# A change to a kernel

A Trainium2 kernel in Tile for eight cores. Each change is traced through the code before it is run; then its result is given, and at the end why.

## The inputs

From the reference program:

~~~python
kernel_name = 'mk_adj_ffn_d1_adj_r2_bdda69'
~~~

The reference program's inputs, by name, type and shape, before any split over the cores:

~~~text
x: bfloat16 [8192, 128]
adj: bfloat16 [8192, 8192]
L0_gnn_gcn_w: bfloat16 [128, 128]
L0_gnn_gcn_b: bfloat16 [128]
L0_gnn_ln_g: bfloat16 [128]
L0_gnn_ln_b: bfloat16 [128]
L0_gnn_w_in: bfloat16 [128, 512]
L0_gnn_conv_w: bfloat16 [256, 4]
L0_gnn_conv_b: bfloat16 [256]
L0_gnn_w_xp: bfloat16 [256, 40]
L0_gnn_w_dt: bfloat16 [8, 256]
L0_gnn_b_dt: bfloat16 [256]
L0_gnn_A_log: bfloat16 [256, 16]
L0_gnn_D_skip: bfloat16 [256]
L0_gnn_w_out: bfloat16 [256, 128]
L0_ffn_W_ih: bfloat16 [512, 128]
L0_ffn_W_hh: bfloat16 [512, 128]
L0_ffn_b_ih: bfloat16 [512]
L0_ffn_b_hh: bfloat16 [512]
L0_ffn_W_lin: bfloat16 [2, 128]
L0_ffn_b_lin: bfloat16 [2]
L0_ffn_fw_att: bfloat16 [1, 128]
L0_ffn_bw_att: bfloat16 [1, 128]
~~~

## The kernel

This version passes the check below. Lines that stand in the diff are not repeated here, as marked.

~~~python
import numpy as np
import concourse.bass as bass
from concourse import masks, mybir
A = mybir.ActivationFunctionType
O = mybir.AluOpType
BF = mybir.dt.bfloat16
F32 = mybir.dt.float32
G8 = [list(range(8))]
# ... lines 9 to 16 stand in the diff
    def __init__(self, tc, ins, outs):
        self.tc, self.nc, self.ins, self.out = tc, tc.nc, ins, outs[0]
    def load_x(self, wp):
        nc = self.nc
# ... lines 21 to 36 stand in the diff
        f = lambda k: ins["L0_ffn_" + k]
        def get(q, name, shape, src, dtype=BF):
            t = wp.tile(shape, dtype, name=name)
            q.dma_start(out=t[:] if len(src.shape) == len(shape) else t[:].rearrange("p a b -> p (a b)"), in_=src)
            return t
        sy, po = nc.sync, nc.gpsimd
# ... lines 43 to 50 stand in the diff
        sy.dma_start(out=R[2:4], in_=g("D_skip").rearrange("(m p) -> m p", p=P))
        sy.dma_start(out=R[4:5], in_=f("fw_att")[:, :])
        sy.dma_start(out=R[5:6], in_=f("bw_att")[:, :])
        sy.dma_start(out=R[6:8], in_=f("W_lin")[:, :])
        flat = g("A_log").rearrange("c n -> (c n)")
        for m in range(2):
            sy.dma_start(
                out=R[8 + 2 * m : 10 + 2 * m],
                in_=flat[bass.ds(self.pid * 256 + m * 2048, 256)].rearrange("(h l) -> h l", h=2),
            )
        self.w_in = get(sy, "w_in", [P, 512], g("w_in")[:, :])
        self.cw = get(
            sy, "cw", [P, 256, 4], g("conv_w")[:, :].rearrange("c k -> (c k)").unsqueeze(0).to_broadcast([P, 1024])
        )
        self.w_xp = get(po, "w_xp", [P, 2, 40], g("w_xp").rearrange("(m p) k -> p m k", p=P))
        self.w_dt = get(po, "w_dt", [8, 256], g("w_dt")[:, :])
        self.conv_row = get(po, "conv_row", [1, 256], row(g("conv_b")[:]))
        self.dt_row = get(po, "dt_row", [1, 256], row(g("b_dt")[:]))
        oh = np.zeros((32, 4, 8, 16), np.float32)
        for t in range(4):
            for c in range(8):
                oh[8 * t + c, t, c, :] = 1.0
        tab = nc.inline_tensor(oh.reshape(32, 512), name="oh_tab")
        self.oh = get(po, "oh", [32, 4, P], tab[:, :])
        tab = nc.inline_tensor(
            np.ascontiguousarray(oh.reshape(32, 4, 128).transpose(2, 1, 0)).reshape(128, 128), name="ohT_tab"
        )
        self.ohT = get(po, "ohT", [P, 4, 32], tab[:, :])
        self.w_out = get(po, "w_out", [P, 2, P], g("w_out").rearrange("(m p) d -> p m d", p=P))
        self.wih = get(po, "wih", [P, 4, P], f("W_ih").rearrange("(g p) d -> p g d", p=P))
        self.whh = get(po, "whh", [P, 4, P], f("W_hh").rearrange("(g p) d -> p g d", p=P))
        self.lb2 = wp.tile([2, 512], BF, name="lb2")
        po.dma_start(out=self.lb2[0:1], in_=row(f("b_ih")[:]))
        po.dma_start(out=self.lb2[1:2], in_=row(f("b_hh")[:]))
        self.blin = get(po, "blin", [P, 2], row(f("b_lin")[:]).to_broadcast([P, 2]))
        n = np.arange(32)
        before = (n[None, None, :] < (np.arange(4)[None, :] * 8 + np.arange(8)[:, None])[:, :, None]).astype(np.float32)
        tab = nc.inline_tensor(before.reshape(8, 128), name="before_tab")
        self.before = get(po, "before", [P, 4, 32], tab[bass.ds(self.pid, 1), :].to_broadcast([P, P]), F32)
    def prep_vectors(self, wp, pp):
        nc = self.nc
        ps = pp.tile([P, 8, P], BF, name="tp")
        nc.tensor.transpose(ps[:, 0, 0:16], self.rows_in[:], self.ident[0:16, 0:16])
        self.vec = wp.tile([P, 16], F32, name="vec")
        nc.scalar.activation(self.vec[:], ps[:, 0, 0:16], A.Copy)
        place = dict(ln_g=(0, 1), ln_b=(1, 1), D=(2, 2), fw=(4, 1), bw=(5, 1), W0=(6, 1), W1=(7, 1), alog=(8, 4))
        self.v = {k: self.vec[:, a : a + w] for k, (a, w) in place.items()}
    def prep_weights(self, wp, pp):
        nc = self.nc
        w_xp = self.w_xp
        self.wk = wp.tile([P, 4, 256], BF, name="wk")
        nc.vector.tensor_mul(
            self.wk[:],
            self.w_in[:, 0:256].unsqueeze(1).to_broadcast([P, 4, 256]),
            self.cw[:].rearrange("p c k -> p k c"),
        )
        ps = pp.tile([P, 8, P], BF, name="tp")
        for m in range(2):
            nc.tensor.transpose(ps[0:8, m], w_xp[:, m, 0:8], self.ident[:])
# ... lines 110 to 116 stand in the diff
        self.Aneg = wp.tile([P, 4], F32, name="Aneg")
        nc.scalar.activation(self.Aneg[:], self.v["alog"], A.Exp)
        nc.vector.tensor_scalar(self.Aneg[:], self.Aneg[:], -1.0, None, O.mult)
    def prep_lstm(self, wp, pp):
        nc = self.nc
        self.wihT = wp.tile([P, 4, P], BF, name="wihT")
        self.whhT = wp.tile([P, 4, P], BF, name="whhT")
        for src, dst in ((self.wih, self.wihT), (self.whh, self.whhT)):
            ps = pp.tile([P, 8, P], BF, name="tp")
            for k in range(4):
                nc.tensor.transpose(ps[:, k], src[:, GATES[k]], self.ident[:])
            nc.scalar.activation(dst[:], ps[:, 0:4], A.Copy)
        e = nc.gpsimd
        self.ones2 = wp.tile([2, 512], BF, name="ones2")
        e.memset(self.ones2[:], 1.0)
        self.thr = wp.tile([P, 1], F32, name="thr")
        e.tensor_sub(self.thr[:], self.blin[:, 0:1], self.blin[:, 1:2])
        self.fmb = wp.tile([P, 1], F32, name="fmb")
        e.tensor_sub(self.fmb[:], self.v["fw"], self.v["bw"])
        nfw = wp.tile([P, 1], F32, name="nfw")
        e.tensor_scalar(nfw[:], self.v["fw"], -1.0, None, O.mult)
        self.diag = {}
        for key, sc in (("2", 2.0), ("nfw", nfw[:]), ("fmb", self.fmb[:])):
            t = wp.tile([P, P], BF, name="diag" + key)
            e.tensor_scalar(t[:], self.ident[:], sc, None, O.mult)
            self.diag[key] = t
        self.W1c = wp.tile([P, P], BF, name="W1c")
        e.tensor_copy(self.W1c[:], self.v["W1"].to_broadcast([P, P]))
        self.W0c = wp.tile([P, P], BF, name="W0c")
        e.tensor_scalar(self.W0c[:], self.v["W0"].to_broadcast([P, P]), -1.0, None, O.mult)
    def rstd(self, out, var):
        nc = self.nc
        nc.scalar.activation(out, var, A.Ln, bias=self.eps[:])
        nc.scalar.activation(out, out, A.Exp, scale=-0.5)
    def norm_x(self, sp, dst):
        nc, tc = self.nc, self.tc
# ... lines 153 to 170 stand in the diff
            return
        s, j, hf = n // 8, n // 4 % 2, n % 4
        av = self.ins["adj"].rearrange("(s r j p) k -> s j r p k", s=NSEG, r=8, j=2)
        raw = self.pools["adj"].tile([P, 16, P], BF, name="raw")
        self.nc.sync.dma_start(
            out=raw[:].rearrange("p t k -> p (t k)"),
# ... lines 177 to 263 stand in the diff
        zp = pp.tile([P, 512], F32, name="fr")
        for m in range(2):
            nc.tensor.matmul(
                zp[:, m * 256 : m * 256 + 256],
                self.w_in[:, 256 + m * P : 256 + m * P + P],
                hT[:, 4:260],
                start=True,
                stop=True,
            )
        nc.gpsimd.tensor_copy(hT[:, 0:4], edge[:, bass.ds(self.gpid, 1)].rearrange("p o c -> p (o c)"))
        self.last_edge = edge
        yield
        xc = pp.tile([P, 512], F32, name="fr")
        for m in range(2):
            o = xc[:, m * 256 : m * 256 + 256]
# ... lines 279 to 286 stand in the diff
            for k in range(2):
                nc.tensor.matmul(o, self.wc[:, k, m * P : m * P + P], u[:, k], start=k == 0, stop=False)
            nc.tensor.matmul(o, self.dt_row[:, m * P : m * P + P], self.ones_row[:, 0:256], start=False, stop=True)
        bc = pp.tile([P, 512], F32, name="fr")
        for k in range(2):
# ... lines 292 to 301 stand in the diff
        nc.vector.tensor_tensor(dd[:, :, 0], half(sf), half(dp), O.max)
        nc.vector.tensor_mul(dd[:, :, 1], dd[:, :, 0], u[:])
# ... lines 304 to 311 stand in the diff
            for m in range(2):
                n += cc.remote_dma_broadcast_einops(
                    rx[m * 16 : m * 16 + 16], dd[:, m], remote_sem=sem, rearrange="R (S q) v t -> S q v R t"
                )
            n += cc.remote_dma_broadcast_einops(bca[:], bcs[:], remote_sem=sem, repeat="R p t -> S p R t")
            cc.wait_inc(sem, n, acquire=[rx[:], bca[:]])
        for m in range(2):
            nc.vector.scalar_tensor_tensor(
# ... lines 320 to 332 stand in the diff
            rep[key] = sp.tile([P, T], BF, name=key + "rep")
            nc.sync.dma_start(
                out=rep[key][:],
                in_=bca[lo : lo + 16].rearrange("n r t -> n (r t)").unsqueeze(0).to_broadcast([8, 16, T]),
            )
            if key == "B":
                self.load_dtu(s, 0)
        self.reps[s] = (dt, rep)
    def load_dtu(self, s, t):
        rx = self.ready[s][0]
        dtu = self.pools["scan"].tile([P, 2048], BF, name="dtu")
        self.nc.sync.dma_start(
            out=dtu[:],
# ... lines 346 to 394 stand in the diff
                    yp[:, b * 32 : b * 32 + 32], ch[t][:, b * P : b * P + P], self.ohT[:, t], start=t == 0, stop=t == 3
                )
            if b == 7:
# ... lines 398 to 406 stand in the diff
                yT[:].rearrange("p r j c -> p r (j c)"),
                ys[:].rearrange("p r j c -> p r (j c)"),
                remote_sem=sem,
                rearrange="R p S f -> S p R f",
# ... lines 411 to 423 stand in the diff
        y2 = sp.tile([P, 2, 256], BF, name="y2")
        yv = ps[:, 0:4].rearrange("p (m j) t -> p m (j t)", m=2)
        nc.vector.tensor_mul(y2[:], yv, sz[:])
# ... lines 427 to 433 stand in the diff
            xj = x2[:, j * P : j * P + P]
# ... lines 435 to 449 stand in the diff
            for v in range(2):
                nc.tensor.transpose(ps[:, v * 2 + j], both[:, v, j], self.ident[:])
# ... lines 452 to 459 stand in the diff
            cc.wait_inc(sem, n, acquire=[dst])
        yield
    def lstm(self, lp, pp):
        nc, tc = self.nc, self.tc
        G = pp.tile([P, 2, 4, 512], F32, name="G", bufs=1)
        hold = [None, None]
        delta = [None, None]
        bnd = [None, None]
        last_E = [None, None]
        for it in range(NITER):
            E = lp.tile([P, 40, 2], F32, name="E", bufs=2)
            nc.gpsimd.memset(E[:, 0:1], 0.0)
            for hf in range(2):
                two = lambda ap: ap.rearrange("p (s t) -> p s t", s=2)
                for g in range(4):
                    o = two(G[:, hf, g])
                    if it == 0:
                        nc.tensor.matmul(o, self.wihT[:, g], self.xT[:, 2 * hf : 2 * hf + 2, 1], start=True, stop=False)
                        nc.tensor.matmul(
                            G[:, hf, g], self.lb2[:, GATES[g] * P : GATES[g] * P + P], self.ones2[:], start=False, stop=True
                        )
                    else:
                        nc.tensor.matmul(
                            o, self.whhT[:, g], delta[hf][:, :, 0:256], start=False, stop=True, skip_group_check=True
                        )
                io = lp.tile([P, 2, 512], BF, name="io")
                sf = lp.tile([P, 512], F32, name="sf")
                tg = lp.tile([P, 512], BF, name="tg")
                nc.scalar.activation(tg[:], G[:, hf, 3], A.Tanh)
                nc.scalar.activation(io[:], G[:, hf, 0:2], A.Sigmoid)
                nc.scalar.activation(sf[:], G[:, hf, 2], A.Sigmoid)
                nc.vector.tensor_mul(tg[:], tg[:], io[:, 0])
                c = lp.tile([P, 2, 256], F32, name="c")
                for k in range(2):
                    sl = slice(k * 256, k * 256 + 256)
                    init = bnd[hf][:, k, 1:2] if it else 0.0
                    nc.vector.tensor_tensor_scan(c[:, k], sf[:, sl], tg[:, sl], init, O.mult, O.add)
                th = lp.tile([P, 2, 256], BF, name="th")
                nc.scalar.activation(th[:], c[:], A.Tanh)
                H = lp.tile([P, 2, 256], BF, name="H%d" % hf)
                nc.vector.tensor_mul(H[:], th[:], two(io[:, 1]))
                D = lp.tile([P, 2, 257], BF, name="D%d" % hf)
                if it:
                    nc.vector.tensor_sub(D[:, :, 1:257], H[:], hold[hf][:])
                else:
                    nc.vector.tensor_copy(D[:, :, 1:257], H[:])
                hold[hf] = H
                delta[hf] = D
                snd = lp.tile([P, 2, 2], F32, name="snd%d" % hf)
                nc.gpsimd.tensor_copy(snd[:, :, 0:1], H[:, :, 255:256])
                nc.gpsimd.tensor_copy(snd[:, :, 1:2], c[:, :, 255:256])
                dst = E[:, 1 + hf * 16 : 17 + hf * 16].rearrange("p (s r) v -> p s r v", s=2)
                with tc.collective(replica_groups=G8, shared_outs=[dst], sems=1) as cc:
                    (sem,) = cc.sems
                    n = cc.remote_dma_broadcast_einops(dst, snd[:], remote_sem=sem, repeat="R p s v -> S p s R v")
                    cc.wait_inc(sem, n, acquire=[dst])
                old = bnd[hf]
                bnd[hf] = lp.tile([P, 2, 2], F32, name="bnd%d" % hf)
                nc.vector.tensor_copy(
                    bnd[hf][:],
                    E[:, bass.ds(self.vpid + 16 * hf, 16)].rearrange("p (s r) v -> p s r v", s=2)[:, :, 0],
                )
                if it:
                    nc.vector.tensor_sub(D[:, :, 0:1], bnd[hf][:, :, 0:1], old[:, :, 0:1])
                else:
                    nc.vector.tensor_copy(D[:, :, 0:1], bnd[hf][:, :, 0:1])
        self.H = hold
        self.D = delta
    def attention(self, lp, pp):
        nc, tc = self.nc, self.tc
        w = lp.tile([P, 4, 256], BF, name="w", bufs=1)
        inc = lp.tile([P, 4, 256], BF, name="inc", bufs=1)
        tot = lp.tile([P, 4], F32, name="tot", bufs=1)
        one = lp.tile([P, 256], BF, name="one", bufs=1)
        nc.gpsimd.memset(one[:], 1.0)
        for hf in range(2):
            H = self.H[hf]
            ps = pp.tile([P, 2, 256], F32, name="lg", bufs=2)
            nc.tensor.matmul(ps[:], self.W1c[:], H[:], start=True, stop=False)
            nc.tensor.matmul(ps[:], self.W0c[:], H[:], start=False, stop=True)
            nc.vector.scalar_tensor_tensor(w[:, 2 * hf : 2 * hf + 2], ps[:], self.thr[:], H[:], O.is_gt, O.mult)
            for k in range(2):
                s = 2 * hf + k
                nc.vector.tensor_tensor_scan(inc[:, s], one[:], w[:, s], 0.0, O.mult, O.add)
        nc.vector.reduce_sum(tot[:], w[:], axis=mybir.AxisListType.X)
        tots = lp.tile([P, 4, 8], F32, name="tots", bufs=1)
        with tc.collective(replica_groups=G8, shared_outs=[tots[:]], sems=1) as cc:
            (sem,) = cc.sems
            n = cc.remote_dma_broadcast_einops(tots[:], tot[:], remote_sem=sem, repeat="R p s -> S p s R")
            cc.wait_inc(sem, n, acquire=[tots[:]])
        tv = tots[:].rearrange("p s r -> p (s r)")
        m8 = lp.tile([P, 4, 32], F32, name="m8", bufs=1)
        nc.vector.tensor_mul(m8[:], tv.unsqueeze(1).to_broadcast([P, 4, 32]), self.before[:])
        off = lp.tile([P, 4], F32, name="off", bufs=1)
        al = lp.tile([P, 1], F32, name="al", bufs=1)
        nc.vector.reduce_sum(off[:], m8[:], axis=mybir.AxisListType.X)
        nc.vector.reduce_sum(al[:], tv, axis=mybir.AxisListType.X)
        nc.vector.tensor_mul(al[:], al[:], self.v["bw"])
        nc.vector.tensor_scalar(off[:], off[:], self.fmb[:], al[:], O.mult, O.add)
        cb = lp.tile([P, 4, P], BF, name="cb", bufs=1)
        nc.vector.tensor_copy(cb[:], off[:].unsqueeze(2).to_broadcast([P, 4, P]))
        po = pp.tile([P, 4, 2, P], F32, name="po", bufs=1)
        res = lp.tile([P, 4, 2, P], BF, name="res", bufs=1)
        for s in range(4):
            H = self.H[s // 2][:, s % 2]
            for j in range(2):
                for i, (l, r) in enumerate(
                    (
                        (self.xT[:, s, 0], self.ident),
                        (H, self.diag["2"]),
                        (w[:, s], self.diag["nfw"]),
                        (inc[:, s], self.diag["fmb"]),
                    )
                ):
                    nc.tensor.matmul(po[:, s, j], l.rearrange("p (t j) -> p j t", j=2)[:, j], r[:], start=i == 0, stop=False)
                nc.tensor.matmul(po[:, s, j], cb[:, s], self.ident[:], start=False, stop=True)
        nc.vector.tensor_copy(res[:, 0:2], po[:, 0:2])
        nc.scalar.activation(res[:, 2:4], po[:, 2:4], A.Copy)
        fin = lp.tile([P, 4, 8, 2 * P], BF, name="fin", bufs=1)
        with tc.collective(replica_groups=G8, shared_outs=[fin[:]], sems=1) as cc:
            (sem,) = cc.sems
            n = cc.remote_dma_broadcast_einops(
                fin[:], res[:].rearrange("p s j d -> p s (j d)"), remote_sem=sem, repeat="R p s f -> S p s R f"
            )
            cc.wait_inc(sem, n, acquire=[fin[:]])
        nc.sync.dma_start(
# ... lines 586 to 613 stand in the diff
            self.xT = wp.tile([P, NSEG, 2, 256], BF, name="xT")
            self.state = wp.tile([P, 4], F32, name="state")
            with (
                tc.sbuf_pool(name="xn", bufs=1) as xp,
                tc.sbuf_pool(name="adj", bufs=ADJ_BUFS) as ap,
                tc.sbuf_pool(name="adjT", bufs=6) as atp,
                tc.sbuf_pool(name="work", bufs=2) as sp,
                tc.sbuf_pool(name="seg", bufs=3) as seg,
                tc.sbuf_pool(name="scan", bufs=2) as scp,
                tc.tile_pool(name="dram", bufs=2, space=bass.MemoryType.DRAM) as dp,
                tc.psum_pool(name="ps", bufs=2) as pp,
                tc.manual_schedule(),
            ):
                self.pools = dict(adj=ap, adjT=atp, work=sp, seg=seg, scan=scp, dram=dp, psum=pp)
                self.xn = xp.tile([P, 8, 8, P], BF, name="xn")
                self.load_x(wp)
# ... lines 630 to 654 stand in the diff
                with tc.psum_pool(name="ps3", bufs=1) as pp:
                    self.attention(lp, pp)
def kernel(tc, ins, outs):
    Kernel(tc, ins, outs).run()
~~~

## The check

Each version is built for the chip and then run in the instruction-level simulator with its race detector on. The run must end, and the outputs must be finite and agree with the reference within bounds. A version can fail by a data race, a semaphore race, a deadlock, NaN or inf, wrong values, a read of memory that it has not written, or a refusal by the build. The simulator fills memory that was never written with NaN and refuses most reads of bytes that still belong to an earlier tile. Tile gives a tile its slot at its first write; tiles of one tag take their slots in the order in which the code first writes them, while other ready work may be reordered; a deadlock over slots is found when the kernel is built. The race detector takes semaphore waits and drains, with what follows from them, as order. Queue order serves between TensorE's matmuls and transposes, except in the row-tile case below; on another engine it does not order a compute instruction's write after an earlier compute instruction's read, whatever the distance. It also counts as data races, when nothing orders them, two engines on one PSUM bank and 32-partition quadrant, reads included; two matmuls from different row tiles of one tiling mode into one bank and quadrant; and two Pool instructions in which different Q7 cores both read or both write the same 16 partitions, the cores being counted from each operand's start partition. A wait on an engine's compute instruction covers its earlier compute instructions. Most reads of SBUF or PSUM bytes last written under another tensor's name are refused, padding included.

## Change 1, to the kernel above

~~~diff
--- before.py
+++ after.py
@@ -9,8 +9,12 @@
 P = 128
 NSEG = 4
 NITER = 6
+LAG = 4
+RATE = 2.25
+LOAD_HOPS = 5
 ADJ_BUFS = 5
 GATES = (0, 3, 1, 2)
+EXP_LN = "natural_log_exp_and_others"
 def input_shard_spec():
     return {}
 class Kernel:
@@ -21,16 +25,18 @@
         self.xo = wp.tile([P, NSEG, 2, P], BF, name="xo")
         xv = self.ins["x"].rearrange("(s r j p) d -> s p r j d", s=NSEG, r=8, j=2)
         for s in range(NSEG):
-            nc.sync.dma_start(
+            (nc.sync, nc.scalar)[s % 2].dma_start(
                 out=self.xo[:, s],
                 in_=xv[s][:, bass.ds(self.pid, 1)].rearrange("p r j d -> p (r j) d"),
             )
         self.ident = wp.tile([P, P], BF, name="ident")
         masks.make_identity(nc, self.ident[:])
-        self.ones_row = wp.tile([1, 512], BF, name="ones_row")
-        nc.gpsimd.memset(self.ones_row[:], 1.0)
         self.eps = wp.tile([P, 1], F32, name="eps")
         nc.gpsimd.memset(self.eps[:], 1e-5)
+        nc.scalar.preload_act_table_set(EXP_LN)
+        self.rows_in = wp.tile([16, P], BF, name="rows_in")
+        nc.gpsimd.memset(self.rows_in[:], 0.0)
+        self.ones_row = wp.tile([1, 512], BF, name="ones_row")
     def load_consts(self, wp):
         nc, ins = self.nc, self.ins
         g = lambda k: ins["L0_gnn_" + k]
@@ -43,8 +49,7 @@
         row = lambda ap: ap.unsqueeze(0)
         self.gcn_w = get(sy, "gcn_w", [P, P], g("gcn_w")[:, :])
         self.gcn_b = get(sy, "gcn_b", [1, P], row(g("gcn_b")[:]))
-        self.rows_in = wp.tile([16, P], BF, name="rows_in")
-        nc.vector.memset(self.rows_in[:], 0.0)
+        po.memset(self.ones_row[:], 1.0)
         R = self.rows_in
         sy.dma_start(out=R[0:1], in_=row(g("ln_g")[:]))
         sy.dma_start(out=R[1:2], in_=row(g("ln_b")[:]))
@@ -110,7 +115,7 @@
         xpT = wp.tile([8, 2, P], BF, name="xpT")
         nc.vector.tensor_copy(xpT[:], ps[0:8, 0:2])
         self.wc = wp.tile([P, 2, 256], BF, name="wc")
-        pw = pp.tile([P, 512], F32, name="fr")
+        pw = pp.tile([P, 512], F32, name="misc", bufs=1)
         for m in range(2):
             nc.tensor.matmul(pw[:, m * 256 : m * 256 + 256], xpT[:, m], self.w_dt[:], start=True, stop=True)
         nc.vector.tensor_copy(self.wc[:].rearrange("p m c -> p (m c)"), pw[:])
@@ -153,18 +158,25 @@
         mine = sp.tile([P, 8, P], BF, name="xn_mine", bufs=1)
         mv = sp.tile([P, 8, 2], F32, name="mv", bufs=1)
         rs = sp.tile([P, 8], F32, name="rs8", bufs=1)
-        for i in range(8):
-            st = sp.tile([P, 6], F32, name="st")
-            nc.vector.bn_stats(st[:], self.xo[:, i // 2, i % 2])
-            nc.vector.bn_aggr(mv[:, i], st[:])
-        self.rstd(rs[:], mv[:, :, 1])
-        for i in range(8):
-            nc.vector.tensor_scalar(
-                mine[:, i], self.xo[:, i // 2, i % 2], mv[:, i, 0:1], rs[:, i : i + 1], O.subtract, O.mult
-            )
         with tc.collective(replica_groups=G8, shared_outs=[dst[:]], sems=1) as cc:
             (r,) = cc.sems
-            n = cc.remote_dma_broadcast_einops(dst[:], mine[:], remote_sem=r, repeat="R p i d -> S p R i d")
+            n = 0
+            for h in range(2):
+                sl = slice(4 * h, 4 * h + 4)
+                for i in range(4 * h, 4 * h + 4):
+                    st = sp.tile([P, 6], F32, name="st", bufs=4)
+                    nc.vector.bn_stats(st[:], self.xo[:, i // 2, i % 2])
+                    nc.vector.bn_aggr(mv[:, i], st[:])
+                self.rstd(rs[:, sl], mv[:, sl, 1])
+            for h in range(2):
+                sl = slice(4 * h, 4 * h + 4)
+                for i in range(4 * h, 4 * h + 4):
+                    (nc.gpsimd if i % 4 == 3 else nc.vector).tensor_scalar(
+                        mine[:, i], self.xo[:, i // 2, i % 2], mv[:, i, 0:1], rs[:, i : i + 1], O.subtract, O.mult
+                    )
+                n += cc.remote_dma_broadcast_einops(
+                    dst[:, :, sl], mine[:, sl], remote_sem=r, repeat="R p i d -> S p R i d"
+                )
             cc.wait_inc(r, n, acquire=[dst[:]])
     def load_adj(self, n):
         if n >= 32:
@@ -177,87 +189,101 @@
             in_=av[s][j][bass.ds(self.pid, 1), :, hf * 2048 : hf * 2048 + 2048].rearrange("r p k -> (r p) k"),
         )
         self.raws[n] = raw
-    def gcn(self, s, lag, split):
-        nc = self.nc
-        sp, pp = self.pools["work"], self.pools["psum"]
-        hT = self.pools["seg"].tile([P, 4 + 256], BF, name="hT")
-        self.hT[s] = hT
+    def adj_stream(self):
+        nc = self.nc
+        pp = self.pools["psum"]
         aT = {}
-        agg = {}
+        todo = []
         def mm(q):
-            j, hf = q // 4, q % 4
+            b, hf = q // 4, q % 4
             if hf == 0:
-                agg[j] = pp.tile([P, P], F32, name="agg", bufs=1)
+                self.agg[b] = pp.tile([P, P], F32, name="agg", bufs=1)
             for k in range(16):
                 nc.tensor.matmul(
-                    agg[j][:], self.xn[:, k // 2, hf * 2 + k % 2], aT[q][:, k],
+                    self.agg[b][:], self.xn[:, k // 2, hf * 2 + k % 2], aT[q][:, k],
                     start=hf + k == 0, stop=hf == 3 and k == 15,
                 )
             del aT[q]
-        def rows(j):
-            aggT = sp.tile([P, P], BF, name="aggT")
-            nc.scalar.activation(aggT[:], agg[j][:], A.Copy)
-            hp = pp.tile([P, 512], F32, name="fr")
-            nc.tensor.matmul(hp[:, 0:P], aggT[:], self.gcn_w[:], start=True, stop=False)
-            nc.tensor.matmul(hp[:, 0:P], self.ones_row[:, 0:P], self.gcn_b[:], start=False, stop=True)
-            hr = sp.tile([P, P], F32, name="hr")
-            nc.scalar.activation(hr[:], hp[:, 0:P], A.Relu)
-            st = sp.tile([P, 6], F32, name="st")
-            mv = sp.tile([P, 2], F32, name="mv1")
-            nc.vector.bn_stats(st[:], hr[:])
-            nc.vector.bn_aggr(mv[:], st[:])
-            rs = sp.tile([P, 1], F32, name="rs1")
-            self.rstd(rs[:], mv[:, 1:2])
-            hn = sp.tile([P, P], BF, name="hn")
-            nc.vector.tensor_scalar(hn[:], hr[:], mv[:, 0:1], rs[:], O.subtract, O.mult)
-            ps = pp.tile([P, 8, P], BF, name="tp")
-            nc.tensor.transpose(ps[:, 0], hn[:], self.ident[:])
-            nc.scalar.activation(
-                hT[:, 4 + j * P : 4 + j * P + P], ps[:, 0], A.Identity, bias=self.v["ln_b"], scale=self.v["ln_g"]
-            )
-        for q in range(8 + lag):
-            if q < 8:
-                n = s * 8 + q
-                raw = self.raws.pop(n)
-                aT[q] = self.pools["adjT"].tile([P, 16, P], BF, name="aT")
-                for i in range(2):
-                    ps = pp.tile([P, 8, P], BF, name="tp")
-                    for k in range(8):
-                        nc.tensor.transpose(ps[:, k], raw[:, i * 8 + k], self.ident[:])
-                    if (q * 2 + i) % split == split - 1:
-                        nc.vector.tensor_copy(aT[q][:, i * 8 : i * 8 + 8], ps[:])
-                    else:
-                        nc.scalar.activation(aT[q][:, i * 8 : i * 8 + 8], ps[:], A.Copy)
-                    if i == 1:
-                        self.load_adj(n + ADJ_BUFS)
-                        if q >= lag:
-                            mm(q - lag)
-                    yield
-            else:
-                mm(q - lag)
+            if hf == 3:
+                aggT = self.pools["work"].tile([P, P], BF, name="aggT")
+                nc.scalar.activation(aggT[:], self.agg.pop(b)[:], A.Copy)
+                self.chains.append(self.rows(b, aggT))
+        for q in range(32):
+            raw = self.raws.pop(q)
+            aT[q] = self.pools["adjT"].tile([P, 16, P], BF, name="aT")
+            for i in range(2):
+                ps = pp.tile([P, 8, P], BF, name="tp")
+                for k in range(8):
+                    nc.tensor.transpose(ps[:, k], raw[:, i * 8 + k], self.ident[:])
+                if (q * 2 + i) % self.split == self.split - 1:
+                    nc.vector.tensor_copy(aT[q][:, i * 8 : i * 8 + 8], ps[:])
+                else:
+                    nc.scalar.activation(aT[q][:, i * 8 : i * 8 + 8], ps[:], A.Copy)
+                if i == 1:
+                    self.load_adj(q + ADJ_BUFS)
+                    todo.append(q)
+                if len(todo) > LAG:
+                    mm(todo.pop(0))
+                if todo and q >= 2 * LAG and len(todo) > 1:
+                    mm(todo.pop(0))
                 yield
-            if q - lag == 3:
-                rows(0)
-        rows(1)
-        yield
+        while todo:
+            mm(todo.pop(0))
+            yield
+    def rows(self, b, aggT):
+        nc = self.nc
+        sp, pp = self.pools["work"], self.pools["psum"]
+        s, j = b // 2, b % 2
+        if j == 0:
+            self.hT[s] = self.pools["seg"].tile([P, 4 + 256], BF, name="hT")
+        hT = self.hT[s]
+        yield
+        yield from self.take("misc")
+        hp = pp.tile([P, 512], F32, name="misc", bufs=1)
+        nc.tensor.matmul(hp[:, 0:P], aggT[:], self.gcn_w[:], start=True, stop=False)
+        nc.tensor.matmul(hp[:, 0:P], self.ones_row[:, 0:P], self.gcn_b[:], start=False, stop=True)
+        hr = sp.tile([P, P], F32, name="hr")
+        nc.scalar.activation(hr[:], hp[:, 0:P], A.Relu)
+        self.locks.discard("misc")
+        yield
+        st = sp.tile([P, 6], F32, name="st", bufs=4)
+        mv = sp.tile([P, 2], F32, name="mv1")
+        nc.vector.bn_stats(st[:], hr[:])
+        nc.vector.bn_aggr(mv[:], st[:])
+        rs = sp.tile([P, 1], F32, name="rs1")
+        self.rstd(rs[:], mv[:, 1:2])
+        yield
+        hn = sp.tile([P, P], BF, name="hn")
+        nc.vector.tensor_scalar(hn[:], hr[:], mv[:, 0:1], rs[:], O.subtract, O.mult)
+        yield
+        ps = pp.tile([P, 8, P], BF, name="tp")
+        nc.tensor.transpose(ps[:, 0], hn[:], self.ident[:])
+        nc.vector.tensor_scalar(
+            hT[:, 4 + j * P : 4 + j * P + P], ps[:, 0], self.v["ln_g"], self.v["ln_b"], O.mult, O.add
+        )
+        if j == 1:
+            self.chains.append(self.front(s))
+        yield
+    def take(self, key):
+        while key in self.locks:
+            yield
+        self.locks.add(key)
     def front(self, s):
         nc, tc = self.nc, self.tc
         sp, pp, seg = self.pools["work"], self.pools["psum"], self.pools["seg"]
+        yield from self.take("front")
         hT = self.hT.pop(s)
         edge = seg.tile([P, 9, 4], BF, name="edge")
         if s == 0:
             nc.vector.memset(edge[:, 0], 0.0)
         else:
             nc.gpsimd.tensor_copy(edge[:, 0], self.last_edge[:, 8])
-        while self.cc_busy:
-            yield
         with tc.collective(replica_groups=G8, shared_outs=[edge[:, 1:9]], sems=1) as cc:
             (r,) = cc.sems
             n = cc.remote_dma_broadcast_einops(
                 edge[:, 1:9], hT[:, 256:260], remote_sem=r, repeat="R p c -> S p R c"
             )
             cc.wait_inc(r, n, acquire=[edge[:, 1:9]])
-        yield
         sz = seg.tile([P, 2, 256], BF, name="sz")
         u = sp.tile([P, 2, 256], BF, name="u")
         flat = lambda t: t[:].rearrange("p m t -> p (m t)")
@@ -279,8 +305,11 @@
             for k in range(4):
                 nc.tensor.matmul(o, self.wk[:, k, m * P : m * P + P], hT[:, 1 + k : 257 + k], start=k == 0, stop=False)
             nc.tensor.matmul(o, self.conv_row[:, m * P : m * P + P], self.ones_row[:, 0:256], start=False, stop=True)
+        yield
         nc.scalar.activation(flat(sz), zp[:], A.Silu)
         nc.scalar.activation(flat(u), xc[:], A.Silu)
+        nc.scalar.preload_act_table_set(EXP_LN)
+        yield
         dp = pp.tile([P, 512], F32, name="fr")
         for m in range(2):
             o = dp[:, m * 256 : m * 256 + 256]
@@ -292,10 +321,11 @@
             nc.tensor.matmul(bc[0:32, 0:256], self.w_xp[:, k, 8:40], u[:, k], start=k == 0, stop=k == 1)
         sf = sp.tile([P, 512], F32, name="sf", bufs=1)
         nc.vector.tensor_scalar(sf[:], dp[:], 30.0, None, O.min)
+        bcs = sp.tile([32, 256], BF, name="bcs")
+        nc.vector.tensor_copy(bcs[:], bc[0:32, 0:256])
+        yield
         nc.scalar.activation(sf[:], sf[:], A.Exp)
         nc.scalar.activation(sf[:], sf[:], A.Ln, bias=1.0)
-        bcs = sp.tile([32, 256], BF, name="bcs")
-        nc.scalar.activation(bcs[:], bc[0:32, 0:256], A.Copy)
         yield
         dd = sp.tile([P, 2, 2, 256], BF, name="dd")
         half = lambda t: t[:].rearrange("p (m t) -> p m t", m=2)
@@ -304,8 +334,6 @@
         uds = seg.tile([P, 2, 256], BF, name="uds")
         rx = self.pools["dram"].tile([32, 2, 8, 256], BF, name="rx")
         bca = self.pools["dram"].tile([32, 8, 256], BF, name="bca")
-        while self.cc_busy:
-            yield
         with tc.collective(replica_groups=G8, shared_outs=[rx[:], bca[:]], sems=1) as cc:
             (sem,) = cc.sems
             n = 0
@@ -320,13 +348,18 @@
                 uds[:, m], u[:, m], self.v["D"][:, m : m + 1], sz[:, m], O.mult, O.mult
             )
         self.ready[s] = (rx, bca, sz, uds)
-        yield
+        self.locks.discard("front")
+        yield
+        self.load_scan(s)
+        for _ in range(LOAD_HOPS):
+            yield
+        self.loaded.add(s)
     def load_scan(self, s):
         nc = self.nc
         rx, bca, _, _ = self.ready[s]
         sp = self.pools["scan"]
         T = 2048
-        dt = sp.tile([32, T], BF, name="dt", bufs=1)
+        dt = sp.tile([32, T], BF, name="dt")
         nc.sync.dma_start(out=dt[:], in_=rx[:, 0].rearrange("c r t -> c (r t)"))
         rep = {}
         for key, lo in (("B", 0), ("C", 16)):
@@ -346,49 +379,45 @@
             in_=rx[8 * t : 8 * t + 8, 1].rearrange("c r t -> c (r t)").unsqueeze(1).to_broadcast([8, 16, 2048]),
         )
         self.dtus[s, t] = dtu
-    def decays(self, s, t):
+    def decays(self, s, t, half):
         nc = self.nc
         dt = self.reps[s][0]
-        dA = self.pools["scan"].tile([P, 2048], F32, name="dA")
-        for c in range(4):
-            ps = self.pools["psum"].tile([P, 512], F32, name="rep", bufs=3)
+        if half == 0:
+            self.dAs[s, t] = self.pools["scan"].tile([P, 2048], F32, name="dA")
+        dA = self.dAs[s, t]
+        for c in range(2 * half, 2 * half + 2):
+            ps = self.pools["psum"].tile([P, 512], F32, name="rep")
             nc.tensor.matmul(ps[:], self.oh[:, t], dt[:, c * 512 : c * 512 + 512], start=True, stop=True)
             nc.scalar.activation(dA[:, c * 512 : c * 512 + 512], ps[:], A.Exp, scale=self.Aneg[:, t : t + 1])
-        self.dAs[s, t] = dA
-    def scan(self, s):
-        nc = self.nc
-        sp, pp = self.pools["scan"], self.pools["psum"]
-        T = 2048
-        ch = []
-        self.load_scan(s)
-        self.decays(s, 0)
-        for t in range(4):
-            dA, dtu, rep = self.dAs.pop((s, t)), self.dtus.pop((s, t)), self.reps[s][1]
-            if t < 3:
-                self.load_dtu(s, t + 1)
-            nc.vector.tensor_mul(dtu[:], dtu[:], rep["B"][:])
-            h = sp.tile([P, T], BF, name="h")
-            hc = sp.tile([P, T], BF, name="hc%d" % t, bufs=1)
-            for c in range(2):
-                sl = slice(c * 1024, c * 1024 + 1024)
-                init = h[:, 1023:1024] if c else (0.0 if s == 0 else self.state[:, t : t + 1])
-                nc.vector.tensor_tensor_scan(h[:, sl], dA[:, sl], dtu[:, sl], init, O.mult, O.add)
-                if c == 1 and s < NSEG - 1:
-                    nc.gpsimd.tensor_copy(self.state[:, t : t + 1], h[:, T - 1 : T])
-                nc.gpsimd.tensor_mul(hc[:, sl], h[:, sl], rep["C"][:, sl])
-                if c == 0:
-                    yield
-            if t < 3:
-                self.decays(s, t + 1)
-            ch.append(hc)
-            yield
-        self.chs[s] = ch
+    def scan_step(self, s, t, c):
+        nc = self.nc
+        sp = self.pools["scan"]
+        dA, dtu, rep = self.dAs[s, t], self.dtus[s, t], self.reps[s][1]
+        if c == 0:
+            self.h = sp.tile([P, 2048], BF, name="h")
+            self.chs.setdefault(s, []).append(sp.tile([P, 2048], BF, name="hc", bufs=6))
+        h, hc = self.h, self.chs[s][t]
+        sl = slice(c * 1024, c * 1024 + 1024)
+        nc.vector.tensor_mul(dtu[:, sl], dtu[:, sl], rep["B"][:, sl])
+        init = h[:, 1023:1024] if c else (0.0 if s == 0 else self.state[:, t : t + 1])
+        nc.vector.tensor_tensor_scan(h[:, sl], dA[:, sl], dtu[:, sl], init, O.mult, O.add)
+        if c == 1 and s < NSEG - 1:
+            nc.gpsimd.tensor_copy(self.state[:, t : t + 1], h[:, 2047:2048])
+        nc.gpsimd.tensor_mul(hc[:, sl], h[:, sl], rep["C"][:, sl])
+        ns, nt = (s, t + 1) if t < 3 else (s + 1, 0)
+        if c == 0 and t < 3:
+            self.load_dtu(s, t + 1)
+        if ns in self.loaded and ((ns, nt) not in self.dAs or c == 1):
+            for half in (range(2) if c == 1 and (ns, nt) not in self.dAs else (c,)):
+                self.decays(ns, nt, half)
     def back(self, s):
         nc, tc = self.nc, self.tc
         sp, pp, seg = self.pools["work"], self.pools["psum"], self.pools["seg"]
         _, _, sz, uds = self.ready.pop(s)
         ch = self.chs.pop(s)
-        yp = pp.tile([P, 512], F32, name="fr")
+        yield
+        yield from self.take("misc")
+        yp = pp.tile([P, 512], F32, name="misc", bufs=1)
         for b in range(16):
             for t in range(4):
                 nc.tensor.matmul(
@@ -398,9 +427,8 @@
                 yield
         ys = sp.tile([P, 8, 2, 32], BF, name="ys")
         nc.scalar.activation(ys[:].rearrange("p r j c -> p (r j c)"), yp[:], A.Copy)
+        self.locks.discard("misc")
         yT = sp.tile([P, 8, 2, 32], BF, name="yT")
-        while self.cc_busy:
-            yield
         with tc.collective(replica_groups=G8, shared_outs=[yT[:]], sems=1) as cc:
             (sem,) = cc.sems
             n = cc.remote_dma_broadcast_einops(
@@ -411,13 +439,15 @@
             )
             cc.wait_inc(sem, n, acquire=[yT[:]])
         yield
-        ps = pp.tile([P, 8, P], BF, name="tp")
         tmp = sp.tile([P, 2, 2, P], BF, name="tmp", bufs=1)
         for m in range(2):
             for j in range(2):
                 nc.gpsimd.tensor_copy(
                     tmp[:, m, j].rearrange("p (r q) -> p r q", r=8), yT[:, :, j, m * 16 : m * 16 + 16]
                 )
+        yield
+        yield
+        ps = pp.tile([P, 8, P], BF, name="tp")
         for m in range(2):
             for j in range(2):
                 nc.tensor.transpose(ps[:, m * 2 + j], tmp[:, m, j], self.ident[:])
@@ -427,7 +457,8 @@
         nc.vector.tensor_add(y2[:], y2[:], uds[:])
         yield
         both = sp.tile([P, 2, 2, P], BF, name="both")
-        x2 = pp.tile([P, 512], F32, name="fr")
+        yield from self.take("misc")
+        x2 = pp.tile([P, 512], F32, name="misc", bufs=1)
         mv = sp.tile([P, 2, 2], F32, name="mv2")
         rs = sp.tile([P, 2], F32, name="rs2")
         for j in range(2):
@@ -435,15 +466,17 @@
             for m in range(2):
                 nc.tensor.matmul(xj, y2[:, m, j * P : j * P + P], self.w_out[:, m], start=m == 0, stop=False)
             nc.tensor.matmul(xj, self.ident[:], self.xo[:, s, j], start=False, stop=True)
-            st = sp.tile([P, 6], F32, name="st")
+            st = sp.tile([P, 6], F32, name="st", bufs=4)
             nc.vector.bn_stats(st[:], xj)
             nc.vector.bn_aggr(mv[:, j], st[:])
         self.rstd(rs[:], mv[:, :, 1])
+        yield
         nc.scalar.activation(both[:, 0], x2[:, 0:256].rearrange("p (j d) -> p j d", j=2), A.Copy)
         for j in range(2):
             nc.vector.tensor_scalar(
                 both[:, 1, j], x2[:, j * P : j * P + P], mv[:, j, 0:1], rs[:, j : j + 1], O.subtract, O.mult
             )
+        self.locks.discard("misc")
         yield
         ps = pp.tile([P, 8, P], BF, name="tp")
         for j in range(2):
@@ -452,8 +485,6 @@
         snd = self.xT[:, s]
         nc.vector.tensor_copy(snd.rearrange("p v t -> p (v t)"), ps[:, 0:4].rearrange("p a t -> p (a t)"))
         dst = self.x2all[:, :, s * 2048 : s * 2048 + 2048].rearrange("p v (r t) -> p v r t", r=8)
-        while self.cc_busy:
-            yield
         with tc.collective(replica_groups=G8, shared_outs=[dst], sems=1) as cc:
             (sem,) = cc.sems
             n = cc.remote_dma_broadcast_einops(dst, snd, remote_sem=sem, repeat="R p v t -> S p v R t")
@@ -586,28 +617,52 @@
             out=self.out.rearrange("(s r p j) d -> p (s r) (j d)", s=4, r=8, j=2),
             in_=fin[:].rearrange("p s r f -> p (s r) f"),
         )
-    def weave(self, main, aux):
-        live = [[g, a, n, 0.0] for g, a, n in aux]
-        k = 0
-        done = False
-        while not done or live:
-            for e in list(live):
-                if k < e[1]:
-                    continue
-                e[3] += e[2]
-                while e[3] >= 1.0:
-                    e[3] -= 1.0
-                    if next(e[0], "end") == "end":
-                        live.remove(e)
-                        break
-            if not done and next(main, "end") == "end":
-                done = True
-            k += 1
+    def hop(self):
+        for g in list(self.chains):
+            if next(g, "end") == "end":
+                self.chains.remove(g)
+    def pipeline(self, wp, pp):
+        adj = self.adj_stream()
+        self.split = 2
+        n = 0
+        while 0 not in self.loaded:
+            next(adj, None)
+            if n == 5:
+                self.prep_vectors(wp, pp)
+            if n == 8:
+                self.prep_weights(wp, pp)
+            self.hop()
+            n += 1
+        self.split = 4
+        self.decays(0, 0, 0)
+        self.decays(0, 0, 1)
+        credit = 0.0
+        for s in range(NSEG):
+            while s not in self.loaded:
+                next(adj, None)
+                self.hop()
+            if (s, 0) not in self.dAs:
+                self.decays(s, 0, 0)
+                self.decays(s, 0, 1)
+            for t in range(4):
+                for c in range(2):
+                    self.scan_step(s, t, c)
+                    for _ in range(3):
+                        self.hop()
+                        credit += RATE / 3
+                        if credit >= 1.0:
+                            credit -= 1.0
+                            next(adj, None)
+            if s == 0:
+                self.prep_lstm(wp, pp)
+            self.chains.append(self.back(s))
+        while self.chains:
+            self.hop()
     def run(self):
         nc, tc = self.nc, self.tc
         self.pid = nc.partition_id()
         self.vpid = self.gpid = self.pid
-        self.cc_busy = False
+        self.chains, self.locks, self.loaded, self.agg = [], set(), set(), {}
         self.raws, self.hT, self.ready, self.reps, self.dtus, self.dAs, self.chs = {}, {}, {}, {}, {}, {}, {}
         with tc.sbuf_pool(name="w", bufs=1) as wp, tc.tile_pool(name="keep", bufs=1, space=bass.MemoryType.DRAM) as kp:
             self.x2all = kp.tile([P, 2, 8192], BF, name="x2all")
@@ -630,25 +685,8 @@
                 for n in range(ADJ_BUFS):
                     self.load_adj(n)
                 self.norm_x(sp, self.xn)
-                g0 = self.gcn(0, 4, 2)
                 self.load_consts(wp)
-                for i, _ in enumerate(g0):
-                    if i == 12:
-                        self.prep_vectors(wp, pp)
-                self.prep_weights(wp, pp)
-                self.weave(self.gcn(1, 1, 2), [(self.front(0), 0, 0.5)])
-                self.prep_lstm(wp, pp)
-                for s in range(NSEG):
-                    aux = []
-                    if s + 1 < NSEG:
-                        aux.append((self.front(s + 1), 1, 1.0))
-                    if s > 0:
-                        aux.append((self.back(s - 1), 1, 1.0))
-                    if s + 2 < NSEG:
-                        aux.append((self.gcn(s + 2, 1, 4), 0, 2.25))
-                    self.weave(self.scan(s), aux)
-                for _ in self.back(NSEG - 1):
-                    pass
+                self.pipeline(wp, pp)
             with tc.sbuf_pool(name="lstm", bufs=2) as lp:
                 with tc.psum_pool(name="ps2", bufs=1) as pp, tc.manual_schedule():
                     self.lstm(lp, pp)
~~~

### Trace

**Step 1. Hunks in order.**
- Constants LAG=4, RATE=2.25, LOAD_HOPS=5, EXP_LN.
- `load_x`: `xo` loads alternate between sync and scalar queues; `rows_in` memset moves here on GpSimd; the `ones_row` memset moves to `load_consts`.
- `pw` takes PSUM tag `misc`, bufs=1.
- `norm_x`: two halves, one tile in four on GpSimd, two broadcasts on one semaphore.
- `gcn` splits into `adj_stream` and `rows`; `hT` is made in `rows`.
- `front`: a lock, added yields, `bcs` copied by VectorE, then `load_scan`.
- `dt` bufs 1→2, `rep` PSUM 3→2, `hc` one tag with bufs=6.
- `back`: `yp` and `x2` use `misc` under a lock.
- `weave` becomes `hop`/`pipeline`.

**Step 2. PSUM banks.** `tp` is 8·128·2 = 2048 B, one bank, two slots. `fr` 2, `agg` 1, `misc` 1, `rep` 2. The sum is 8. The old sum was 2+2+1+3 = 8. The eight banks hold it.

**Step 3. SBUF.** `dt` adds 4 KiB, `hc` 8 KiB, `st` a little. Rough totals in KiB: adj 20, adjT 24, xn 16, scan 8+16+8+16+8+24 = 80, work about 22, seg about 8, w about 26. That is near 196 against about 208 usable, so it fits, with a margin above 5 KiB.

**Step 4. New operands and first writers.** `rows_in` is memset before `R = self.rows_in` and its DMAs. `ones_row` is filled by `po.memset` in `load_consts`, before `pipeline`. `rows` reads `v["ln_g"]` from `prep_vectors` at n=5. GpSimd's `tensor_scalar` takes SBUF operands only (`xo`, `mv`, `rs`), so the no-PSUM rule holds. VectorE reads bf16 `ps[:, 0]` from PSUM with two fp32 `[P,1]` scalars of one dtype, and computes x·g+b, what `A.Identity` gave. `bcs` reads one PSUM input. All legal.

**Step 5. `norm_x`.** For h=0, `sl`=0:4, `dst[:, :, 0:4]` is [P,8,4,P] against "S p R i d"; h=1 takes 4:8. Together they cover `xn`. Can the single wait be met early? `n +=` sums both broadcasts and `cc.wait_inc(r, n, ...)` waits for the whole total, as the `rx` collective does with its three. The stats for both halves are written before either read of `rs`. Compute now sits inside the collective's `with`; how the builder treats that is not printed.

**Step 6. `adj_stream` by hand.** Call k is q=k//2, i=k%2. At k=9 `todo` has 5 entries, so `mm(0)`; k=11, 13, 15 give mm 1 to 3, and `rows(0)` is queued. From q=8 the second `if` drains: k=16 to 19 give mm 4 to 7. At k=22 `todo` has one entry, so none. Afterwards block b ends at k=8b+9: 25, 33, 41, 49, 57; mm(31) comes at k=64 through `while todo`. Live `aT` peaks at 5 (k=16: 4..7 and 8) against 6. `agg` is copied out at hf==3 before the next block's first matmul. Every q gets one `mm`.

**Step 7. `misc`.** `pw` takes no lock at n=8, but the first `rows` arrives at n=15. `rows` allocates, reads and discards without a yield. `yp` and `x2` cross yields, but the lock stays held until after `ys` and after `both[:, 1, j]`. No new `misc` write is issued between a holder's writes and reads.

**Step 8. Start-up hops.** `rows(0)` runs hops 15–19, `rows(1)` 19–23, `front(0)` 24–29: zp 24, xc 25, Silu 26, dp/bc 27, Exp/Ln 28, collective 29. Its two `fr` slots hold zp+xc, then dp+bc after both Silu reads. `load_scan(0)` is at 30, `loaded` at 35. `rows(3)` ends at 37, so `front(1)` runs 38–43 and `load_scan(1)` is at 44.

**Step 9. Does `load_scan(1)` starve slots?** Scan 0 owns hops 36–59, three per step, so hop 44 follows `scan_step(0,1,0)`. `dtu` (0,1) and (0,2) hold both slots, and (1,0) is wanted. Its DMA waits on the multiply of `scan_step(0,1,1)`, later in the code. VectorE's work before that multiply needs `rep` B, already loaded, and adjacency tiles loaded five q earlier, ahead on the sync queue. So VectorE gets there without this DMA.

Next, (0,3), issued at step (2,0), waits for (0,2)'s last multiply at (2,1), again independent of it.

Would a first write coded before the old holder's last read be refused? The removed code did that: with `hc%d` at bufs=1, `scan(s)` wrote `hc0` at weave trip 0, and `back(s - 1)`, entered at trip 1, read the old one. That version passes, so the ordering alone is no refusal. The cost here is a stall.

**Step 10. Later segments.** Credit grows 0.75 per hop, giving three adjacency steps in four hops. k=41 falls at hop 43, k=49 at 54. `rows(5)` runs 55–59; `front(2)` 60–65, `load_scan(2)` 66, after scan 0 ended, so `rep` and `dt` slots of segment 0 have no read left in the code. k=64 is at hop 74, `rows(7)` 75–79, `front(3)` 80–85, `load_scan(3)` 86, after scan 1 ended at 83. `sz(3)` at 82 needs `sz(0)`, last read near hop 65 by `back(0)` (queued after 59). These close.

**Step 11. `hc` and `dA`.** `hc(1,2)` is the seventh tile, at step 4 of scan 1, after hop 71. `back(0)` finished `yp` at hop 62, so its slot's readers come earlier. For `dA`, at (t,0) half 0 of t+1 is written; t−1 was fully read. At (t,1) the pair exists, so only half 1 runs. If `loaded` arrives between, `range(2)` runs both. For s=3, ns=4 is never loaded. Each half is made once.

**Step 12. Order across segments.** `state` is written at c=1 and read next segment as before. `last_edge` is set in segment order, because the `front` lock and the list order keep fronts serial. Collectives are issued by the same Python order on all cores.

**Step 13. Weighing.** The riskiest new access is the `dtu(1,0)` load during scan 0; it closes on `nc.vector.tensor_mul(dtu[:, sl], ...)` at c=1, which depends on nothing behind that DMA. The unseen treatment of compute inside the collective and of `preload_act_table_set` leave some doubt. No fault was found, so a pass is forecast.

Verdict before the run: it passes the check (chance of passing: 77 in 100).

### Result

The version passed the check.

## Why change 1 passed

A near version deadlocked:

~~~text
concourse.bass_interp.DeadlockException: Deadlock detected!
Tile hc0_1696 (needed by I-1699, InstTensorTensor from kernel.py::406) is waiting for a slot of tag 'hc0' (without tag= or offset=, a tile's tag is its name) of pool 'scan' (bufs=1); all of that tag's slots are held by hc0_1109.
Tile dtu_1941 (needed by I-1942, InstDMACopy from kernel.py::377) is waiting for a slot of tag 'dtu' (without tag= or offset=, a tile's tag is its name) of pool 'scan' (bufs=2); all of that tag's slots are held by dtu_1330, dtu_1700.
If the tiles on a line above must be live at the same time, raise bufs= for their tag or give some of them another tag.
[cut]
~~~

From that version to this one:

~~~diff
--- before.py
+++ after.py
@@ -396,5 +396,5 @@
         if c == 0:
             self.h = sp.tile([P, 2048], BF, name="h")
-            self.chs.setdefault(s, []).append(sp.tile([P, 2048], BF, name="hc%d" % t, bufs=1))
+            self.chs.setdefault(s, []).append(sp.tile([P, 2048], BF, name="hc", bufs=6))
         h, hc = self.h, self.chs[s][t]
         sl = slice(c * 1024, c * 1024 + 1024)
~~~

The easiest place to break is the first write of segment 1's first `hc`, the Pool multiply in `scan_step(1, 0, 0)`. It is coded before hop 60, while `back(0)`, which reads segment 0's four `hc` tiles, issues its `yp` matmuls only at hops 61 and 62.

With `bufs=6` that tile and the next take slots five and six. The seventh, `hc(1,2)`, comes at step 4, after hop 71, so its slot's readers are already coded.

With `name="hc%d" % t, bufs=1` the message shows `hc0_1696`, needed by I-1699, waiting on `hc0_1109`. The rest of the cycle is likely, since the message is cut: `front(2)` runs before `back(0)` in each hop. Its Pool copy into `hT[:, 0:4]` queues behind I-1699. Its `xc` matmuls at hop 61 need that copy and stand ahead of `yp` on TensorE, whose reads would free the slot. The `dtu_1941` line is likely a follower.

The old kernel also wrote `hc0` before `back(s - 1)` read it. There `front` had a `yield` after its collective and `back` had none before `yp`, so `xc` came at trip 3, after `yp` at trips 1 and 2.

The rule, from the message: when all of its tag's slots are held, a tile waits until one is released. The build finds such a cycle, so nothing reaches a chip.

The trace in hindsight. The forecast was right. Step 11 decided it: `hc(1,2)` is the seventh tile, first written after hop 71, and `back(0)` ends `yp` at hop 62; both recount correctly. No step that the forecast rests on proved false. Steps 9 and 13 were loose in stopping at the multiply: the last read of a `dtu` tile is by the `tensor_tensor_scan` after it, which does not need the later DMA either, so the argument holds. Step 13 called the `dtu(1,0)` load riskiest; that load does close, but the near version shows `hc` nearer to failure. Step 11 counted only the seventh tile, and no step followed the Pool and TensorE queues through `hT[:, 0:4]`. The pass settles the doubts over compute inside the collective and `preload_act_table_set` for the build and the simulator only. Step 3's total is a rough sum over the printed tile shapes; the pass shows only that the tiles fit.

To carry over. When a change moves a consumer later among interleaved generators, count how many tiles of a tag are written before the oldest one's last read is coded, and check whether that read is queued behind work that waits on the blocked writer's engine.
